# A change to a kernel

A Trainium2 kernel in Tile for eight cores. Each change is traced through the code before it is run; then its result is given, and at the end why.

## The inputs

From the reference program:

~~~python
kernel_name = 'mk_sandwich_d1_jaxref_r8_2fe901'
~~~

The reference program's inputs, by name, type and shape, before any split over the cores:

~~~text
L0_attn_x: bfloat16 [1, 2048, 128]
L0_attn_Wq: bfloat16 [128, 128]
L0_attn_Wk: bfloat16 [128, 128]
L0_attn_Wv: bfloat16 [128, 128]
L0_attn_gq: bfloat16 [8]
L0_attn_gk: bfloat16 [8]
L0_attn_Wo: bfloat16 [128, 128]
L0_attn_bo: bfloat16 [128]
L0_attn_ln_w: bfloat16 [128]
L0_attn_ln_b: bfloat16 [128]
L0_ffn_ln_gamma: bfloat16 [128]
L0_ffn_ln_beta: bfloat16 [128]
L0_ffn_router_w: bfloat16 [128, 8]
L0_ffn_gate_up_w: bfloat16 [8, 128, 1024]
L0_ffn_down_w: bfloat16 [8, 512, 128]
L0_ffn_shared_gate_up_w: bfloat16 [128, 256]
L0_ffn_shared_down_w: bfloat16 [128, 128]
~~~

## The kernel

This version passes the check below. Lines that stand in the diff are not repeated here, as marked.

~~~python
import math
import numpy as np
import concourse.bass as bass
import concourse.tile as tile
from concourse import mybir
F32 = mybir.dt.float32
BF16 = mybir.dt.bfloat16
F16 = mybir.dt.float16
ACT = mybir.ActivationFunctionType
ALU = mybir.AluOpType
AX = mybir.AxisListType
NCORES = 8
D = 128
H = 16
HD = 8
TOK = 256
NT = TOK // 128
THRESH = 0.29514
SHARP = 15.0
EPS = 1e-5
E = 8
F = 512
FC = F // 128
SIG10 = 1.0 / (1.0 + math.exp(-10.0))
SIGM10 = 1.0 / (1.0 + math.exp(10.0))
ALL = [list(range(NCORES))]
GROUPS = [(0, 0, 64), (0, 64, 64), (1, 0, 64), (1, 64, 32), (1, 96, 32)]
SLOTS = 4
def input_shard_spec():
    return {"L0_attn_x": (None, ("core_a", "core_b", "hbm"), None)}
def kernel(tc, ins, outs):
    nc = tc.nc
    out = outs[0]
    pid = nc.vector.partition_id()
    NG = len(GROUPS)
    eye = np.eye(128, dtype=np.float16)
    hm = np.zeros((128, H, 32), np.float16)
    for p in range(128):
        hm[p, p // HD, :] = 1.0
    rep = np.zeros((128, 128), np.float16)
    for p in range(128):
        rep[p % HD, p] = 1.0
    iot = np.tile(np.arange(E, dtype=np.float16), (128, 1))
    eye_d = nc.inline_tensor(eye, name="eye_table")
    c16_d = nc.inline_tensor(np.concatenate([rep, hm.reshape(128, -1), iot], axis=1), name="c16_table")
    with (
        tc.sbuf_pool(name="const", bufs=1) as cst,
        tc.sbuf_pool(name="work", bufs=2) as wk,
        tc.sbuf_pool(name="sig", bufs=4) as sgp,
# ... lines 50 to 69 stand in the diff
        g8 = cst.tile([HD, 2], BF16, name="g8")
        nc.gpsimd.dma_start(out=g8[:, 0:1], in_=ins["L0_attn_gq"][:].rearrange("(p o) -> p o", o=1))
        nc.gpsimd.dma_start(out=g8[:, 1:2], in_=ins["L0_attn_gk"][:].rearrange("(p o) -> p o", o=1))
        mhalf = cst.tile([128, 1], F32, name="mhalf")
# ... lines 74 to 79 stand in the diff
        for n in range(NT):
            nc.vector.bn_stats(out=st[:, n, :], in_=x_sb[:, n, :])
        for n in range(NT):
            nc.vector.bn_aggr(out=mv[:, n, :], in_=st[:, n, :])
        for n in range(NT):
            nc.vector.tensor_scalar(out=xch[:, n, :], in0=x_sb[:, n, :], scalar1=mv[:, n, 0:1], scalar2=None, op0=ALU.subtract)
        va = wk.tile([128, 2, NT], F32, name="va")
        nc.vector.tensor_scalar(out=va[:, 1, :], in0=mv[:, :, 1], scalar1=1.0 + EPS, scalar2=EPS * EPS, op0=ALU.mult, op1=ALU.add)
        nc.vector.tensor_scalar(out=va[:, 0, :], in0=mv[:, :, 1], scalar1=EPS, scalar2=None, op0=ALU.add)
        sd = wk.tile([128, 2, NT], F32, name="sd")
        nc.scalar.activation(out=sd[:], in_=va[:], func=ACT.Sqrt)
        xT_ps = ps_s.tile([128, NT, 128], F16, name="xT_ps", tag="s")
        xT = wk.tile([128, NT, 128], F16, name="xT")
# ... lines 93 to 118 stand in the diff
        rn = wk.tile([128, NT, 2 * H], F32, name="rn")
        qkh = wk.tile([128, NT, 2 * H, HD], F16, name="qkh")
        dummy = wk.tile([128, 1], F32, name="dummy")
        qmg = [cst.tile([128, H, m], F16, name=f"qm{g}") for g, (n, p0, m) in enumerate(GROUPS)]
        def make_qm(g, h0, h1):
            n, p0, m = GROUPS[g]
            a = m // 32
            nc.vector.tensor_tensor(
                out=qmg[g][:, h0:h1, :].rearrange("p h (a q) -> p h a q", q=32),
                in0=qT[:, n * 128 + p0 : n * 128 + p0 + m].rearrange("p (o a q) -> p o a q", o=1, q=32).to_broadcast([128, h1 - h0, a, 32]),
# ... lines 129 to 153 stand in the diff
                scalar=lim12[:, n : n + 1],
                in1=qk_ps[:, n, 0 : 2 * D].rearrange("p (h d) -> p h d", d=HD),
# ... lines 156 to 190 stand in the diff
            t = cst.tile(shape, dt, name=name)
            later(nc.sync.dma_start(out=t[:], in_=src))
            return t
        hpms = sorted({128 // m for _, _, m in GROUPS})
        wor = {}
        for hpm in hpms:
            wt = cst.tile([128 // hpm, hpm, D], BF16, name=f"wor{hpm}")
            for i in range(H // hpm):
                later(
                    nc.sync.dma_start(
                        out=wt[i * HD : (i + 1) * HD, :, :],
                        in_=ins["L0_attn_Wo"][i * hpm * HD : (i + 1) * hpm * HD, :].rearrange("(hh d) o -> d hh o", hh=hpm),
                    )
                )
            wor[hpm] = wt
        bob = load([128, D], ins["L0_attn_bo"][:].partition_broadcast(128), "bob")
        gbb = cst.tile([128, 2], BF16, name="gbb")
        later(nc.sync.dma_start(out=gbb[:, 0:1], in_=ins["L0_ffn_ln_gamma"][:].rearrange("(p o) -> p o", o=1)))
        later(nc.sync.dma_start(out=gbb[:, 1:2], in_=ins["L0_ffn_ln_beta"][:].rearrange("(p o) -> p o", o=1)))
        rw = load([128, E], ins["L0_ffn_router_w"][:, :], "rw")
        sgu = load([128, 256], ins["L0_ffn_shared_gate_up_w"][:, :], "sgu")
        sdn = load([128, D], ins["L0_ffn_shared_down_w"][:, :], "sdn")
        guw = cst.tile([128, E, 2 * F], BF16, name="guw")
        dnw = cst.tile([128, E, FC, D], BF16, name="dnw")
# ... lines 215 to 292 stand in the diff
                    out=cg[hh * m : (hh + 1) * m, :].rearrange("p (i d) -> p i d", d=HD),
                    in_=acc[hh * m : (hh + 1) * m, g % SLOTS, :].rearrange("p (i hh d) -> p hh i d", hh=hpm, d=HD)[:, hh],
                )
            if g + SLOTS < NG:
                nc.vector.memset(acc[:, g % SLOTS, :], 0.0)
            yield
            cT_ps = ps_m.tile([128, 128], F16, name="cT_ps", tag="m")
            nc.tensor.transpose(cT_ps[:m, :], cg[:], ident)
            cT = wk.tile([128, hpm, m], F16, name="cT", tag="cT")
            nc.vector.tensor_tensor(out=cT[:m], in0=cT_ps[:m, :].rearrange("p (a b) -> p a b", a=hpm), in1=gTg[g][:], op=ALU.mult)
            yield
            a_ps = ps_m.tile([128, D], F32, name="a_ps", tag="m")
            for hh in range(hpm):
                nc.tensor.matmul(a_ps[P, :], lhsT=cT[:m, hh, :], rhs=wog[hpm][:, hh, :], start=hh == 0, stop=hh == hpm - 1)
            a = wk.tile([128, D], F32, name="a", tag="a")
            nc.vector.tensor_tensor(out=a[P], in0=a_ps[P, :], in1=boc[P], op=ALU.add)
            yield
            s = wk.tile([128, 2], F32, name="s12", tag="s12")
            junk = wk.tile([128, 2, D], F32, name="junk", tag="junk")
            nc.vector.scalar_tensor_tensor(out=junk[P, 0], in0=a[P], scalar=1.0 / D, in1=a[P], op0=ALU.mult, op1=ALU.mult, accum_out=s[P, 0:1])
            nc.vector.scalar_tensor_tensor(out=junk[P, 1], in0=a[P], scalar=2.0 / D, in1=xc[P, n, :], op0=ALU.mult, op1=ALU.mult, accum_out=s[P, 1:2])
            v1 = wk.tile([128, 1], F32, name="v1", tag="v1")
            nc.gpsimd.tensor_scalar(out=v1[P], in0=s[P, 0:1], scalar1=1.0, scalar2=EPS, op0=ALU.mult, op1=ALU.add)
            r1 = wk.tile([128, 1], F32, name="r1", tag="r1")
            nc.gpsimd.tensor_tensor(out=r1[P], in0=v1[P], in1=mhalf[P], op=ALU.pow)
            yield
            v2 = wk.tile([128, 2], F32, name="v2", tag="v2")
            nc.vector.scalar_tensor_tensor(out=v2[P, 0:1], in0=s[P, 0:1], scalar=r1[P], in1=s[P, 1:2], op0=ALU.mult, op1=ALU.add)
            nc.vector.scalar_tensor_tensor(out=v2[P, 1:2], in0=v2[P, 0:1], scalar=r1[P], in1=mv[P, n, 1:2], op0=ALU.mult, op1=ALU.add)
            r2 = wk.tile([128, 2], F32, name="r2", tag="r2")
            nc.gpsimd.tensor_scalar(out=r2[P, 0:1], in0=v2[P, 1:2], scalar1=1.0 + EPS, scalar2=EPS * EPS, op0=ALU.mult, op1=ALU.add)
            nc.gpsimd.tensor_tensor(out=r2[P, 1:2], in0=r2[P, 0:1], in1=mhalf[P], op=ALU.pow)
            x1c = wk.tile([128, D], F32, name="x1c", tag="x1c")
            nc.vector.scalar_tensor_tensor(out=x1c[P], in0=a[P], scalar=r1[P], in1=xc[P, n, :], op0=ALU.mult, op1=ALU.add)
            yield
            xb = wk.tile([128, D], F16, name="xb", tag="xb")
            nc.vector.tensor_scalar(out=xb[P], in0=x1c[P], scalar1=r2[P, 1:2], scalar2=None, op0=ALU.mult)
            yield
            bT_ps = ps_m.tile([128, 128], F16, name="bT_ps", tag="m")
            nc.tensor.transpose(bT_ps[:, :m], xb[P], ident[P, p0 : p0 + m])
            bT = wk.tile([128, 128], F16, name="bT", tag="bT")
            nc.vector.tensor_scalar(out=bT[:, :m], in0=bT_ps[:, :m], scalar1=gbb[:, 0:1], scalar2=gbb[:, 1:2], op0=ALU.mult, op1=ALU.add)
            yield
            combT = wk.tile([128, E, 128], F16, name="bTc", tag="bTc")
            def gate_mm(gu, es):
                nf = FC if es[0] < E else 1
                for k, e in enumerate(es):
                    for f in range(nf):
                        lw = guw[:, e, f * 128 : (f + 1) * 128] if e < E else sgu[:, 0:128]
                        o = (k * nf + f) * m
                        nc.tensor.matmul(gu[:, 0, o : o + m], lhsT=lw, rhs=bT[:, :m], start=True, stop=True)
            def up_mm(gu, es):
                nf = FC if es[0] < E else 1
                for k, e in enumerate(es):
                    for f in range(nf):
                        lw = guw[:, e, F + f * 128 : F + (f + 1) * 128] if e < E else sgu[:, 128:256]
                        o = (k * nf + f) * m
                        nc.tensor.matmul(gu[:, 1, o : o + m], lhsT=lw, rhs=combT[:, e, :m] if e < E else bT[:, :m], start=True, stop=True)
            def sig_part(gu, w):
                sgm = wk.tile([128, 512], F16, name="sgm", tag="sgm")
                nc.scalar.activation(out=sgm[:, :w], in_=gu[:, 0, :w], func=ACT.Sigmoid)
                nc.vector.tensor_scalar(out=sgm[:, :w], in0=sgm[:, :w], scalar1=SIGM10, scalar2=None, op0=ALU.max)
                b = wk.tile([128, 512], F16, name="b", tag="b")
                nc.vector.scalar_tensor_tensor(out=b[:, :w], in0=gu[:, 0, :w], scalar=-10.0, in1=sgm[:, :w], op0=ALU.max, op1=ALU.mult)
                return b
            def h_part(gu, b, w):
                h = wk.tile([128, 512], BF16, name="h", tag="h", bufs=4)
                nc.vector.scalar_tensor_tensor(out=h[:, :w], in0=b[:, :w], scalar=10.0 * SIG10, in1=gu[:, 1, :w], op0=ALU.min, op1=ALU.mult)
                return h
            def router():
                l_ps = ps_m.tile([128, E], F32, name="l_ps", tag="m")
                nc.tensor.matmul(l_ps[P], lhsT=bT[:, :m], rhs=rw[:], start=True, stop=True)
                mx = wk.tile([128, 8], F32, name="mx", tag="mx")
# ... lines 366 to 376 stand in the diff
                comb = wk.tile([128, E], F16, name="comb", tag="comb")
                nc.vector.tensor_tensor(out=comb[P], in0=cm[P, 0], in1=cm[P, 1], op=ALU.add)
                dg = wk.tile([128, E, 128], F16, name="dg", tag="dg")
                nc.vector.tensor_tensor(
                    out=dg[P, :, :m],
                    in0=comb[P].unsqueeze(2).to_broadcast([m, E, m]),
                    in1=ident[P, p0 : p0 + m].rearrange("p (o q) -> p o q", o=1).to_broadcast([m, E, m]),
                    op=ALU.mult,
                )
                return dg
            def spread(dg):
                cb = ps_m.tile([128, 512], F32, name="cb", tag="m")
                cbv = cb[:, : E * m].rearrange("p (e q) -> p e q", e=E)
                nc.tensor.matmul(cbv, lhsT=ones[P, :], rhs=dg[P, :, :m], start=True, stop=True)
                nc.vector.tensor_tensor(
                    out=combT[:, :, :m],
                    in0=cbv,
                    in1=bT[:, :m].rearrange("p (o q) -> p o q", o=1).to_broadcast([128, E, m]),
                    op=ALU.mult,
                )
            be = 128 // m
            batches = [[E]] + [list(range(i, i + be)) for i in range(0, E, be)]
            ffn = None
            bursts = []
            pend_y = []
            def y_burst():
                nonlocal ffn
                mm = []
                for es, h in pend_y:
                    nf = FC if es[0] < E else 1
                    for k, e in enumerate(es):
                        for f in range(nf):
                            o = (k * nf + f) * m
                            mm.append((h[:, o : o + m], dnw[:, e, f, :] if e < E else sdn[:]))
                pend_y.clear()
                y = ps_m.tile([128, D], F32, name="y_ps", tag="m")
                for i, (l, r) in enumerate(mm):
                    nc.tensor.matmul(y[P, :], lhsT=l, rhs=r, start=i == 0, stop=i == len(mm) - 1)
                new = wk.tile([128, D], F32, name="ffn", tag="ffn", bufs=3)
                if ffn is None:
                    nc.vector.tensor_copy(out=new[P], in_=y[P, :])
                else:
# ... lines 419 to 425 stand in the diff
                gate_mm(gu, es)
# ... lines 427 to 441 stand in the diff
            nc.vector.bn_stats(out=st6[P], in_=ffn[P])
            m2 = wk.tile([128, 2], F32, name="m2", tag="m2")
            nc.vector.bn_aggr(out=m2[P], in_=st6[P])
            r3 = wk.tile([128, 2], F32, name="r3", tag="r3")
            nc.gpsimd.tensor_scalar(out=r3[P, 0:1], in0=m2[P, 1:2], scalar1=1.0, scalar2=EPS, op0=ALU.mult, op1=ALU.add)
            nc.gpsimd.tensor_tensor(out=r3[P, 1:2], in0=r3[P, 0:1], in1=mhalf[P], op=ALU.pow)
            xr = wk.tile([128, D], F32, name="xr", tag="xr")
            nc.vector.tensor_scalar(out=xr[P], in0=x1c[P], scalar1=mv[P, n, 0:1], scalar2=None, op0=ALU.add)
            yield
            z = wk.tile([128, D], F32, name="z", tag="z")
            nc.vector.tensor_scalar(out=z[P], in0=ffn[P], scalar1=m2[P, 0:1], scalar2=r3[P, 1:2], op0=ALU.subtract, op1=ALU.mult)
            nc.vector.tensor_tensor(out=fin[P, n, :], in0=z[P], in1=xr[P], op=ALU.add)
            yield
            if not tail:
                yield
            ev = evs[g]
# ... lines 458 to 490 stand in the diff
~~~

## The check

Each version is built for the chip and then run in the instruction-level simulator with its race detector on. The run must end, and the outputs must be finite and agree with the reference within bounds. A version can fail by a data race, a semaphore race, a deadlock, NaN or inf, wrong values, a read of memory that it has not written, or a refusal by the build. The simulator fills memory that was never written with NaN and refuses most reads of bytes that still belong to an earlier tile. Tile gives a tile its slot at its first write; tiles of one tag take their slots in the order in which the code first writes them, while other ready work may be reordered; a deadlock over slots is found when the kernel is built.

## Change 1, to the kernel above

~~~diff
--- before.py
+++ after.py
@@ -50,20 +50,21 @@
         tc.psum_pool(name="ps_s", bufs=3) as ps_s,
         tc.psum_pool(name="ps_m", bufs=1) as ps_m,
         tc.sbuf_pool(name="gath", bufs=1) as gp,
+        tc.manual_schedule(engines={mybir.EngineType.PE, mybir.EngineType.Activation, mybir.EngineType.DVE, mybir.EngineType.Pool}),
     ):
         x_sb = cst.tile([128, NT, D], BF16, name="x_sb")
         nc.sync.dma_start(out=x_sb[:], in_=ins["L0_attn_x"][0].rearrange("(n p) d -> p n d", p=128))
         ident = cst.tile([128, 128], F16, name="ident")
         nc.scalar.dma_start(out=ident[:], in_=eye_d[:])
+        wall = cst.tile([128, 3, D], BF16, name="wall")
+        nc.sync.dma_start(out=wall[:, 1, :], in_=ins["L0_attn_Wk"][:, :])
+        nc.scalar.dma_start(out=wall[:, 0, :], in_=ins["L0_attn_Wq"][:, :])
         lnwb = cst.tile([128, 2], BF16, name="lnwb")
         nc.sync.dma_start(out=lnwb[:, 0:1], in_=ins["L0_attn_ln_w"][:].rearrange("(p o) -> p o", o=1))
-        wall = cst.tile([128, 3, D], BF16, name="wall")
-        nc.scalar.dma_start(out=wall[:, 1, :], in_=ins["L0_attn_Wk"][:, :])
         nc.sync.dma_start(out=lnwb[:, 1:2], in_=ins["L0_attn_ln_b"][:].rearrange("(p o) -> p o", o=1))
-        nc.scalar.dma_start(out=wall[:, 0, :], in_=ins["L0_attn_Wq"][:, :])
-        nc.sync.dma_start(out=wall[:, 2, :], in_=ins["L0_attn_Wv"][:, :])
         consts = cst.tile([128, 128 + H * 32 + E], F16, name="consts")
         nc.sync.dma_start(out=consts[:], in_=c16_d[:])
+        nc.sync.dma_start(out=wall[:, 2, :], in_=ins["L0_attn_Wv"][:, :])
         rep_t = consts[0:HD, 0:128]
         hmask = consts[:, 128 : 128 + H * 32].rearrange("p (h q) -> p h q", h=H)
         iota = consts[:, 128 + H * 32 :]
@@ -74,6 +75,14 @@
         nc.gpsimd.memset(mhalf[:], -0.5)
         ones = cst.tile([128, 128], F16, name="ones")
         nc.gpsimd.memset(ones[:], 1.0)
+        mine = gp.tile([128, 2 * TOK], F16, name="mine")
+        every = gp.tile([128, NCORES, 2 * TOK], F16, name="every")
+        fin = gp.tile([128, NT, D], BF16, name="fin")
+        evs = [gp.tile([m, NCORES, D], BF16, name=f"ev{g}") for g, (n, p0, m) in enumerate(GROUPS)]
+        ccm = tc.collective(replica_groups=ALL, shared_outs=[every[:]] + [e[:] for e in evs], sems=1 + NG)
+        cc = ccm.__enter__()
+        warm = wk.tile([128, 1], F32, name="warm")
+        nc.scalar.activation(out=warm[:], in_=ones[:, 0:1], func=ACT.Sqrt)
         st = wk.tile([128, NT, 6], F32, name="st")
         mv = cst.tile([128, NT, 2], F32, name="mv")
         xch = wk.tile([128, NT, D], F16, name="xch")
@@ -93,26 +102,30 @@
         xTs = wk.tile([128, NT, 128], F16, name="xTs")
         for n in range(NT):
             nc.tensor.transpose(xT_ps[:, n, :], xch[:, n, :], ident[:])
+        for n in range(NT):
             nc.vector.tensor_scalar(out=xTs[:, n, :], in0=xT_ps[:, n, :], scalar1=lnwb[:, 0:1], scalar2=None, op0=ALU.mult)
-        sdh = wk.tile([128, NT], F16, name="sdh")
-        nc.vector.tensor_copy(out=sdh[:], in_=sd[:, 1, :])
+            if n == 0:
+                sdh = wk.tile([128, NT], F16, name="sdh")
+                nc.vector.tensor_copy(out=sdh[:], in_=sd[:, 1, :])
         sdT_ps = ps_m.tile([1, NT, 128], F16, name="sdT_ps", tag="m")
         for n in range(NT):
             nc.tensor.transpose(sdT_ps[:, n, :], sdh[:, n : n + 1], ident[:])
         sdT = wk.tile([1, NT, 128], F16, name="sdT")
         nc.vector.tensor_copy(out=sdT[:], in_=sdT_ps[:])
         bq_ps = ps_m.tile([1, 2 * D], F32, name="bq_ps", tag="acc")
+        qk_ps = ps_s.tile([128, NT, 512], F32, name="qk_ps", tag="s")
+        nc.tensor.matmul(qk_ps[:, 0, 0 : 2 * D], lhsT=xTs[:, 0, :], rhs=wall[:, 0:2, :], start=True, stop=False)
         nc.tensor.matmul(bq_ps[:], lhsT=lnwb[:, 1:2], rhs=wall[:, 0:2, :], start=True, stop=True)
+        nc.tensor.matmul(qk_ps[:, 1, 0 : 2 * D], lhsT=xTs[:, 1, :], rhs=wall[:, 0:2, :], start=True, stop=False)
         bq = wk.tile([1, 2 * D], F16, name="bq")
         nc.scalar.copy(out=bq[:], in_=bq_ps[:])
-        nc.scalar.copy(out=xT[:], in_=xT_ps[:])
+        for n in range(NT):
+            nc.tensor.matmul(qk_ps[:, n, 0 : 2 * D], lhsT=sdT[:, n, :], rhs=bq[:], start=False, stop=True)
         rs = cst.tile([128, 2, NT], F32, name="rs")
         nc.vector.reciprocal(out=rs[:], in_=sd[:])
         lim12 = wk.tile([128, NT], F32, name="lim12")
         nc.vector.tensor_scalar(out=lim12[:], in0=rs[:, 1, :], scalar1=1e12, scalar2=None, op0=ALU.mult)
-        mine = gp.tile([128, 2 * TOK], F16, name="mine")
         qT = cst.tile([128, TOK], F16, name="qT")
-        qk_ps = ps_s.tile([128, NT, 512], F32, name="qk_ps", tag="s")
         sq = wk.tile([128, NT, 2 * H, HD], F32, name="sq")
         ss = wk.tile([128, NT, 2 * H], F32, name="ss")
         nrm = wk.tile([128, NT, 2 * H], F32, name="nrm")
@@ -129,25 +142,10 @@
                 in1=hmask[:, h0:h1, :].unsqueeze(2).to_broadcast([128, h1 - h0, a, 32]),
                 op=ALU.mult,
             )
-        gcol_ps = ps_m.tile([128, 2], F32, name="gcol_ps", tag="acc")
-        nc.tensor.matmul(gcol_ps[:], lhsT=rep_t, rhs=g8[:], start=True, stop=True)
-        gcol = cst.tile([128, 2], F32, name="gcol")
-        nc.scalar.copy(out=gcol[:], in_=gcol_ps[:])
-        bd = cst.tile([128, 2, H, HD], F16, name="bd")
-        for t in (1, 0):
-            nc.gpsimd.tensor_scalar(out=bd[:, t], in0=hmask[:, :, 0:HD], scalar1=gcol[:, t : t + 1], scalar2=None, op0=ALU.mult)
-        for n in range(NT):
-            nc.tensor.matmul(qk_ps[:, n, 0 : 2 * D], lhsT=xTs[:, n, :], rhs=wall[:, 0:2, :], start=True, stop=False)
-            nc.tensor.matmul(qk_ps[:, n, 0 : 2 * D], lhsT=sdT[:, n, :], rhs=bq[:], start=False, stop=True)
         gk_ps = ps_s.tile([128, NT, D], F32, name="gk_ps", tag="s")
         v_sb = wk.tile([128, NT, D], F32, name="v_sb")
-        for n in range(NT):
-            nc.scalar.activation(out=sq[:, n].rearrange("p a b -> p (a b)"), in_=qk_ps[:, n, 0 : 2 * D], func=ACT.Square)
-            nc.vector.tensor_reduce(out=ss[:, n, :], in_=sq[:, n], axis=AX.X, op=ALU.add)
-            nc.scalar.activation(out=nrm[:, n, :], in_=ss[:, n, :], func=ACT.Sqrt)
-            if n == NT - 1:
-                nc.scalar.activation(out=dummy[:], in_=nrm[:, n, 0:1], func=ACT.Sigmoid)
-            nc.vector.reciprocal(out=rn[:, n, :], in_=nrm[:, n, :])
+        bd = cst.tile([128, 2, H, HD], F16, name="bd")
+        def l2_scale(n):
             nc.vector.scalar_tensor_tensor(
                 out=qkh[:, n],
                 in0=rn[:, n, :].unsqueeze(2).to_broadcast([128, 2 * H, HD]),
@@ -156,35 +154,105 @@
                 op0=ALU.min,
                 op1=ALU.mult,
             )
+        def l2_transpose(n):
             qkT_ps = ps_m.tile([128, 2, 128], F16, name="qkT_ps", tag="m")
             for t in (0, 1):
                 nc.tensor.transpose(qkT_ps[:, t, :], qkh[:, n, t * H : (t + 1) * H, :].rearrange("p h d -> p (h d)"), ident[:])
+            return qkT_ps
+        def l2_copy(n, qkT_ps):
             nc.vector.tensor_copy(out=qT[:, n * 128 : (n + 1) * 128], in_=qkT_ps[:, 0, :])
             nc.vector.tensor_copy(out=mine[:, n * 128 : (n + 1) * 128], in_=qkT_ps[:, 1, :])
-            if n == 0:
-                make_qm(0, 0, 8)
-                make_qm(0, 8, 16)
+        for n in range(NT):
+            nc.scalar.activation(out=sq[:, n].rearrange("p a b -> p (a b)"), in_=qk_ps[:, n, 0 : 2 * D], func=ACT.Square)
+            nc.vector.tensor_reduce(out=ss[:, n, :], in_=sq[:, n], axis=AX.X, op=ALU.add)
+        for n in range(NT):
+            nc.scalar.activation(out=nrm[:, n, :], in_=ss[:, n, :], func=ACT.Sqrt)
+        nc.scalar.activation(out=dummy[:], in_=nrm[:, NT - 1, 0:1], func=ACT.Sigmoid)
+        nc.scalar.copy(out=xT[:], in_=xT_ps[:])
+        nc.vector.reciprocal(out=rn[:, 0, :], in_=nrm[:, 0, :])
+        l2_scale(0)
+        gcol_ps = ps_m.tile([128, 2], F32, name="gcol_ps", tag="acc")
+        nc.tensor.matmul(gcol_ps[:], lhsT=rep_t, rhs=g8[:], start=True, stop=True)
+        gcol = cst.tile([128, 2], F32, name="gcol")
+        t0_ps = l2_transpose(0)
+        nc.vector.reciprocal(out=rn[:, 1, :], in_=nrm[:, 1, :])
+        l2_copy(0, t0_ps)
+        make_qm(0, 0, 8)
+        make_qm(0, 8, 16)
+        l2_scale(1)
+        nc.vector.tensor_copy(out=gcol[:], in_=gcol_ps[:])
+        for t in (1, 0):
+            nc.vector.tensor_scalar(out=bd[:, t], in0=hmask[:, :, 0:HD], scalar1=gcol[:, t : t + 1], scalar2=None, op0=ALU.mult)
+        flags = {"started": False}
+        accs = {}
+        kv = [mine] + [None] * (NCORES - 1)
+        def unit_list(g, js):
+            m = GROUPS[g][2]
+            kts = [(j, n) for j in js for n in range(NT)]
+            cols = [(j, n, c) for j, n in kts for c in range(0, H * m, 512)]
+            return [(g, cols[i : i + 2]) for i in range(0, len(cols), 2)]
+        def emit_s(u):
+            g, cols = u
+            ps = ps_s.tile([128, 2, 512], F32, name="s_ps", tag="s")
+            q = qmg[g][:].rearrange("p h q -> p (h q)")
+            for k, (j, n, c) in enumerate(cols):
+                nc.tensor.matmul(ps[:, k, :], lhsT=kv[j][:, n * 128 : (n + 1) * 128], rhs=q[:, c : c + 512], start=True, stop=True)
+            sg = sgp.tile([128, 2, 512], F16, name="sg")
+            nc.scalar.activation(out=sg[:], in_=ps[:], func=ACT.Sigmoid, bias=-SHARP * THRESH, scale=SHARP)
+            return sg
+        def emit_av(u, sg):
+            g, cols = u
+            m = GROUPS[g][2]
+            w = HD * (128 // m)
+            acc = accs["acc"]
+            for k, (j, n, c) in enumerate(cols):
+                for b in range(4):
+                    i = c // 128 + b
+                    nc.tensor.matmul(
+                        acc[:, g % SLOTS, i * w : (i + 1) * w],
+                        lhsT=sg[:, k, b * 128 : (b + 1) * 128],
+                        rhs=kv[j][:, TOK + n * 128 + i * w : TOK + n * 128 + (i + 1) * w],
+                        start=not flags["started"],
+                        stop=True,
+                        skip_group_check=True,
+                    )
+                    flags["started"] = True
+        EARLY = 2
+        sched = []
+        for g in range(EARLY):
+            sched += [(u, False) for u in unit_list(g, [0])]
+        NEARLY = len(sched)
+        for g in range(NG):
+            us = unit_list(g, range(0 if g >= EARLY else 1, NCORES))
+            sched += [(u, i == len(us) - 1) for i, u in enumerate(us)]
+        pend = []
+        def push_s(i):
+            u, last = sched[i]
+            pend.append((u, emit_s(u), last))
         for n in range(NT):
             nc.tensor.matmul(qk_ps[:, n, 2 * D : 3 * D], lhsT=xT[:, n, :], rhs=wall[:, 2, :], start=True, stop=True)
+        t1_ps = l2_transpose(1)
+        push_s(0)
+        l2_copy(1, t1_ps)
+        for n in range(NT):
             nc.vector.tensor_scalar(out=v_sb[:, n, :], in0=qk_ps[:, n, 2 * D : 3 * D], scalar1=rs[:, 0, n : n + 1], scalar2=None, op0=ALU.mult)
         for n in range(NT):
             nc.tensor.matmul(gk_ps[:, n, :], lhsT=mine[:, n * 128 : (n + 1) * 128], rhs=bd[:, 1].rearrange("p h d -> p (h d)"), start=True, stop=True)
         nc.vector.tensor_tensor(out=mine[:, TOK:], in0=gk_ps[:].rearrange("p n d -> p (n d)"), in1=v_sb[:].rearrange("p n d -> p (n d)"), op=ALU.mult)
-        every = gp.tile([128, NCORES, 2 * TOK], F16, name="every")
-        fin = gp.tile([128, NT, D], BF16, name="fin")
-        evs = [gp.tile([m, NCORES, D], BF16, name=f"ev{g}") for g, (n, p0, m) in enumerate(GROUPS)]
-        ccm = tc.collective(replica_groups=ALL, shared_outs=[every[:]] + [e[:] for e in evs], sems=1 + NG)
-        cc = ccm.__enter__()
         inc = cc.remote_dma_broadcast_einops(every[:], mine[:], remote_sem=cc.sems[0], repeat="R p f -> S p R f")
         cc.wait_inc(cc.sems[0], inc, acquire=[every[:]])
-        for g in range(1, NG):
-            make_qm(g, 0, H)
-        kv = [mine]
+        accs["acc"] = ps_m.tile([128, SLOTS, D], F32, name="acc", tag="acc")
+        make_qm(1, 0, H)
+        for i in range(1, NEARLY):
+            push_s(i)
+            if len(pend) > 2:
+                pu, psg, pl = pend.pop(0)
+                emit_av(pu, psg)
         last_copy = None
         for j in range(1, NCORES):
             t = cst.tile([128, 2 * TOK], F16, name=f"kv{j}")
             last_copy = nc.vector.tensor_copy(out=t[:], in_=every[:, bass.ds((pid + j) % NCORES, 1), :].rearrange("p o f -> p (o f)"))
-            kv.append(t)
+            kv[j] = t
         def later(d):
             tc.add_manual_dep(d.ins, last_copy.ins.name, mybir.DependencyInfo(mybir.DependencyClass.Sync, mybir.DependencyReason.DATA), reason="after the gather")
         def load(shape, src, name, dt=BF16):
@@ -215,78 +283,53 @@
         for e in range(E):
             later(nc.sync.dma_start(out=guw[:, e, :], in_=ins["L0_ffn_gate_up_w"][e]))
             later(nc.sync.dma_start(out=dnw[:, e, :, :], in_=ins["L0_ffn_down_w"][e].rearrange("(c p) d -> p c d", p=128)))
-        wog = {}
-        for hpm in hpms:
-            p = 128 // hpm
-            wom = wk.tile([128, hpm], F32, name="wom", tag=f"wom{hpm}")
-            nc.vector.tensor_reduce(out=wom[:p], in_=wor[hpm][:], axis=AX.X, op=ALU.add)
-            nc.vector.tensor_scalar(out=wom[:p], in0=wom[:p], scalar1=1.0 / D, scalar2=None, op0=ALU.mult)
-            wt = cst.tile([p, hpm, D], F16, name=f"wog{hpm}")
-            nc.vector.tensor_tensor(out=wt[:], in0=wor[hpm][:], in1=wom[:p].unsqueeze(2).to_broadcast([p, hpm, D]), op=ALU.subtract)
-            wog[hpm] = wt
-        bom = wk.tile([128, 1], F32, name="bom")
-        nc.vector.tensor_reduce(out=bom[:], in_=bob[:], axis=AX.X, op=ALU.add)
-        nc.vector.tensor_scalar(out=bom[:], in0=bom[:], scalar1=1.0 / D, scalar2=None, op0=ALU.mult)
+        wog, bdp, gTg = {}, {}, []
+        xc = cst.tile([128, NT, D], F32, name="xc")
         boc = cst.tile([128, D], F32, name="boc")
-        nc.vector.tensor_scalar(out=boc[:], in0=bob[:], scalar1=bom[:], scalar2=None, op0=ALU.subtract)
-        xc = cst.tile([128, NT, D], F32, name="xc")
-        for n in range(NT):
-            nc.vector.tensor_scalar(out=xc[:, n, :], in0=x_sb[:, n, :], scalar1=mv[:, n, 0:1], scalar2=None, op0=ALU.subtract)
-        bdp = {}
-        for hpm in hpms:
-            bdp[hpm] = cst.tile([128, hpm, H // hpm, HD], F16, name=f"bdp{hpm}")
-            nc.vector.tensor_copy(out=bdp[hpm][:], in_=bd[:, 0].rearrange("p (i hh) d -> p hh i d", hh=hpm))
-        gTg = []
-        for g, (n, p0, m) in enumerate(GROUPS):
-            hpm = 128 // m
-            gt_ps = ps_m.tile([128, 128], F32, name="gt_ps", tag="m")
-            gT = cst.tile([m, hpm, m], F32, name=f"gT{g}")
-            for hh in range(hpm):
-                nc.tensor.matmul(
-                    gt_ps[:m, hh * m : (hh + 1) * m],
-                    lhsT=bdp[hpm][:, hh].rearrange("p i d -> p (i d)"),
-                    rhs=qT[:, n * 128 + p0 : n * 128 + p0 + m],
-                    start=True,
-                    stop=True,
-                )
-            nc.vector.tensor_copy(out=gT[:].rearrange("p a b -> p (a b)"), in_=gt_ps[:m, :])
-            gTg.append(gT)
-        acc = ps_m.tile([128, SLOTS, D], F32, name="acc", tag="acc")
-        flags = {"started": False}
-        def unit_list(g, js):
-            m = GROUPS[g][2]
-            kts = [(j, n) for j in js for n in range(NT)]
-            cols = [(j, n, c) for j, n in kts for c in range(0, H * m, 512)]
-            return [(g, cols[i : i + 2]) for i in range(0, len(cols), 2)]
-        def emit_s(u):
-            g, cols = u
-            ps = ps_s.tile([128, 2, 512], F32, name="s_ps", tag="s")
-            q = qmg[g][:].rearrange("p h q -> p (h q)")
-            for k, (j, n, c) in enumerate(cols):
-                nc.tensor.matmul(ps[:, k, :], lhsT=kv[j][:, n * 128 : (n + 1) * 128], rhs=q[:, c : c + 512], start=True, stop=True)
-            sg = sgp.tile([128, 2, 512], F16, name="sg")
-            nc.scalar.activation(out=sg[:], in_=ps[:], func=ACT.Sigmoid, bias=-SHARP * THRESH, scale=SHARP)
-            return sg
-        def emit_av(u, sg):
-            g, cols = u
-            m = GROUPS[g][2]
-            w = HD * (128 // m)
-            for k, (j, n, c) in enumerate(cols):
-                for b in range(4):
-                    i = c // 128 + b
+        def setup():
+            yield
+            for n in range(NT):
+                nc.vector.tensor_scalar(out=xc[:, n, :], in0=x_sb[:, n, :], scalar1=mv[:, n, 0:1], scalar2=None, op0=ALU.subtract)
+            for hpm in hpms:
+                bdp[hpm] = cst.tile([128, hpm, H // hpm, HD], F16, name=f"bdp{hpm}")
+                nc.vector.tensor_copy(out=bdp[hpm][:], in_=bd[:, 0].rearrange("p (i hh) d -> p hh i d", hh=hpm))
+            yield
+            for g, (n, p0, m) in enumerate(GROUPS):
+                yield
+                hpm = 128 // m
+                if g >= EARLY:
+                    make_qm(g, 0, H)
+                gt_ps = ps_m.tile([128, 128], F32, name="gt_ps", tag="m")
+                gT = cst.tile([m, hpm, m], F32, name=f"gT{g}")
+                for hh in range(hpm):
                     nc.tensor.matmul(
-                        acc[:, g % SLOTS, i * w : (i + 1) * w],
-                        lhsT=sg[:, k, b * 128 : (b + 1) * 128],
-                        rhs=kv[j][:, TOK + n * 128 + i * w : TOK + n * 128 + (i + 1) * w],
-                        start=not flags["started"],
+                        gt_ps[:m, hh * m : (hh + 1) * m],
+                        lhsT=bdp[hpm][:, hh].rearrange("p i d -> p (i d)"),
+                        rhs=qT[:, n * 128 + p0 : n * 128 + p0 + m],
+                        start=True,
                         stop=True,
-                        skip_group_check=True,
                     )
-                    flags["started"] = True
+                nc.vector.tensor_copy(out=gT[:].rearrange("p a b -> p (a b)"), in_=gt_ps[:m, :])
+                gTg.append(gT)
+            for _ in range(4):
+                yield
+            for hpm in hpms:
+                p = 128 // hpm
+                wom = wk.tile([128, hpm], F32, name="wom", tag=f"wom{hpm}")
+                nc.vector.tensor_reduce(out=wom[:p], in_=wor[hpm][:], axis=AX.X, op=ALU.add)
+                nc.vector.tensor_scalar(out=wom[:p], in0=wom[:p], scalar1=1.0 / D, scalar2=None, op0=ALU.mult)
+                wt = cst.tile([p, hpm, D], F16, name=f"wog{hpm}")
+                nc.vector.tensor_tensor(out=wt[:], in0=wor[hpm][:], in1=wom[:p].unsqueeze(2).to_broadcast([p, hpm, D]), op=ALU.subtract)
+                wog[hpm] = wt
+            bom = wk.tile([128, 1], F32, name="bom")
+            nc.vector.tensor_reduce(out=bom[:], in_=bob[:], axis=AX.X, op=ALU.add)
+            nc.vector.tensor_scalar(out=bom[:], in0=bom[:], scalar1=1.0 / D, scalar2=None, op0=ALU.mult)
+            nc.vector.tensor_scalar(out=boc[:], in0=bob[:], scalar1=bom[:], scalar2=None, op0=ALU.subtract)
         def rest(g, tail):
             n, p0, m = GROUPS[g]
             hpm = 128 // m
             P = slice(p0, p0 + m)
+            acc = accs["acc"]
             cg = wk.tile([128, m], F16, name="cg", tag="cg")
             for hh in range(hpm):
                 nc.vector.tensor_copy(
@@ -366,11 +409,13 @@
                 nc.vector.max(out=mx[P], in_=l_ps[P])
                 ix = wk.tile([128, 8], mybir.dt.uint32, name="ix", tag="ix")
                 nc.vector.max_index(out=ix[P], in_max=mx[P], in_values=l_ps[P])
+                ixf = wk.tile([128, 2], F32, name="ixf", tag="ixf")
+                nc.vector.tensor_copy(out=ixf[P], in_=ix[P, 0:2])
+                return mx, ixf
+            def router_weights(mx, ixf):
                 w2 = wk.tile([128, 2], F32, name="w2", tag="w2")
                 nc.scalar.activation(out=w2[P, 0:1], in_=mx[P, 1:2], func=ACT.Sigmoid, bias=mx[P, 0:1], scale=-1.0)
                 nc.scalar.activation(out=w2[P, 1:2], in_=mx[P, 0:1], func=ACT.Sigmoid, bias=mx[P, 1:2], scale=-1.0)
-                ixf = wk.tile([128, 2], F32, name="ixf", tag="ixf")
-                nc.vector.tensor_copy(out=ixf[P], in_=ix[P, 0:2])
                 cm = wk.tile([128, 2, E], F32, name="cm", tag="cm")
                 for i in range(2):
                     nc.vector.tensor_scalar(out=cm[P, i], in0=iota[P], scalar1=ixf[P, i : i + 1], scalar2=w2[P, i : i + 1], op0=ALU.is_equal, op1=ALU.mult)
@@ -419,7 +464,11 @@
                     nc.vector.tensor_tensor(out=new[P], in0=y[P, :], in1=ffn[P], op=ALU.add)
                 ffn = new
             nmm = 0
-            dg = router()
+            rt = router()
+            yield
+            dg = router_weights(*rt)
+            yield
+            ready = []
             for i, es in enumerate(batches):
                 w = len(es) * (FC if es[0] < E else 1) * m
                 gu = ps_s.tile([128, 2, 512], F32, name="gu_ps", tag="s")
@@ -427,15 +476,14 @@
                 if i == 1:
                     spread(dg)
                 up_mm(gu, es)
-                b = sig_part(gu, w)
-                yield
-                h = h_part(gu, b, w)
-                yield
                 if nmm >= 16:
                     y_burst()
                     nmm = 0
-                pend_y.append((es, h))
+                b = sig_part(gu, w)
+                pend_y.append((es, h_part(gu, b, w)))
                 nmm += w // m
+                yield
+                yield
             y_burst()
             yield
             st6 = wk.tile([128, 6], F32, name="st6", tag="st6")
@@ -458,33 +506,23 @@
             k = cc.remote_dma_broadcast_einops(ev[:], fin[P, n, :], remote_sem=cc.sems[1 + g], repeat="R p f -> S p R f")
             cc.wait_inc(cc.sems[1 + g], k, acquire=[ev[:]])
             nc.sync.dma_start(out=out[0].rearrange("(r t) d -> t r d", r=NCORES)[n * 128 + p0 : n * 128 + p0 + m], in_=ev[:])
-        sched = []
-        EARLY = 2
-        for g in range(EARLY):
-            sched += [(u, False) for u in unit_list(g, [0])]
-        for g in range(NG):
-            us = unit_list(g, range(0 if g >= EARLY else 1, NCORES))
-            sched += [(u, i == len(us) - 1) for i, u in enumerate(us)]
-        running = []
+        running = [setup()]
         def step():
             for r in list(running):
                 if next(r, "end") == "end":
                     running.remove(r)
-        pend = []
-        for ui, (u, last) in enumerate(sched):
-            pend.append((u, emit_s(u), last))
-            if len(pend) > 2:
-                pu, psg, pl = pend.pop(0)
-                emit_av(pu, psg)
-                if pl:
-                    running.append(rest(pu[0], pu[0] == NG - 1))
-            step()
-            if u[0] >= NG - 1:
-                step()
-        for pu, psg, pl in pend:
+        def pop_av():
+            pu, psg, pl = pend.pop(0)
             emit_av(pu, psg)
             if pl:
                 running.append(rest(pu[0], pu[0] == NG - 1))
+        for i in range(NEARLY, len(sched)):
+            push_s(i)
+            if len(pend) > 2:
+                pop_av()
+            step()
+        while pend:
+            pop_av()
         while running:
             step()
         ccm.__exit__(None, None, None)
~~~

### Trace

1. The hunks, in order.
   - Setup: enters `tc.manual_schedule(...)` for PE, Activation, DVE and Pool, and reorders DMAs into `wall`, `lnwb` and `consts`.
   - Collective: `mine`, `every`, `fin`, `evs` and `ccm.__enter__()` move up. A `warm` activation is added.
   - Projection: transposes of `xT_ps` are split from their readers, the `qk_ps` matmuls move up around `bq_ps`, and `xT` is copied later.
   - L2 part: split into `l2_scale`, `l2_transpose` and `l2_copy`. `gcol` and `bd` move to DVE.
   - Attention: unit helpers move up, four early units run around the gather, `kv` is prefilled with None, and `acc` goes through `accs`.
   - Setup work becomes the generator `setup()`, with `make_qm` for g >= 2 inside it.
   - `rest`: the router is split by a yield, and each batch does all its work and then yields twice.
   - Main loop: one `step()` per unit. The extra step under `u[0] >= NG - 1` is gone.

2. `warm` reads `ones[:, 0:1]`, which `nc.gpsimd.memset(ones[:], 1.0)` filled above it. Its own output is never read, so it closes. `sdh` reads `sd[:, 1, :]` after the Sqrt that writes it.

3. Does the early `qk_ps` group lose its partial sum? `qk_ps[:, 0, :]` and `qk_ps[:, 1, :]` are 512 fp32 each, so two banks. Each gets one `start=True` and then the `sdT`/`bq` matmul with `start=False`. `bq_ps` sits under tag "acc", another bank. The V matmul's `start=True` into columns 256:384 comes after columns 0:256 were completed. The Trainium skill's PSUM page says such a start clears bits and leaves the data, and both `l2_scale` calls stand ahead of it, so they read intact sums.

4. Tag "s" has 3 slots of 2 banks, first written as `xT_ps`, `qk_ps`, `s_ps` of unit 0, `gk_ps`, then `s_ps` of unit 1. `gk_ps` needs the slot of `xT_ps`, whose last reader, `nc.scalar.copy(out=xT[:], in_=xT_ps[:])`, stands earlier on ACT and feeds the V matmuls ahead of it. Unit 1 needs the slot of `qk_ps` or unit 0, and the readers of both stand earlier. Tags "m" and "acc" have one slot each: `bq_ps`, `gcol_ps`, `acc` follow one another, each read before the next is written. Banks: 6 + 1 + 1 = 8. No cycle here.

5. Unit 0 is `[(0,0,0),(0,0,512)]`, so it reads `mine[:, 0:128]`, written by `l2_copy(0)`, and `qmg[0]`, written by two `make_qm` calls. Unit 1 reads `mine[:, 128:256]`, written by `l2_copy(1)` before it. `emit_av` reads `mine[:, TOK:]` after the product that writes it. Only j = 0 is used before `kv[j] = t`.

6. `bd` on DVE: F16 input, F32 pointer scalar `gcol`, all in SBUF, both starting at partition 0. Legal; `gcol` is written by the copy directly above.

7. Does `setup()` write its tiles in time? Its call 2 makes `xc` and `bdp`, calls 4 to 8 the five `gT` (with `make_qm` 2, 3, 4 in calls 6, 7, 8), and call 12 makes `wog` and `boc`. With t = 0 the first trip of the main loop, call k falls at t = k - 1, so all is written by t = 11. Group 2's first unit comes at t = 28. The first `rest` starts later than t = 11 as well (step 8).

8. Positions in `sched`: early 0-3; group 0 has 14 columns-by-two units, 4-17; group 1, 18-31; group 2 has 16 units, 32-47; group 3 has 8, 48-55; group 4 has 8, 56-63. The early loop leaves positions 2 and 3 in `pend`, so trip t pops position t + 2. `rest(0)` therefore starts at t = 15, `rest(1)` at 29, `rest(2)` at 45, `rest(3)` at 53. The loop ends at t = 59 having popped 61; the drain pops 62 and 63, and `rest(4)` takes its first segment in the first later step, t = 60.

9. Segments of `rest`, counted by yields: 1 `cg`, 2 `cT`, 3 `a`, 4 `s12`, 5 `v2` and `x1c`, 6 `xb`, 7 `bT`, 8 router, 9 weights. Batches follow at 10, 12, 14 and so on. For m = 64, `be` = 2 gives 5 batches, at 10 to 18, then segment 20 is `y_burst` and segment 21 holds `xr`. For m = 32 there are 3 batches, and `xr` falls in segment 17.

10. Three `rest` generators overlap at the end; do the two slots per `wk` tag suffice? Take `x1c = wk.tile([128, D], F32, name="x1c", tag="x1c")` in a pool of `bufs=2`. It is written in segment 5 and last read by `nc.vector.tensor_scalar(out=xr[P], in0=x1c[P], ...)`.
    - `rest(0)`: written t = 19, last read 35. `rest(1)`: written 33, last read 49.
    - `rest(2)`: written 49, last read t = 65.
    - `rest(3)`: written 57, last read t = 69.
    - `rest(4)`: written t = 64.
    At t = 64 both slots belong to `rest(2)` and `rest(3)`. The nearest release is the `xr` of `rest(2)`, one step later.

11. Can that `xr` overtake? Both the write of `x1c` and `xr` are `nc.vector` instructions, and DVE is in the `manual_schedule` set, so its order is the written one. The write of `x1c` for group 4 waits for a slot which only a later DVE instruction frees. Before the change DVE was not pinned, so ready work could pass the waiting write; the removed extra `step()` also drove `rest(2)` ahead during group 4's units. Neither remains.

12. Other tags at that point: `bT` of `rest(2)` is last read by batch 4 at t = 62, and `rest(4)` writes its own at t = 66; `ffn` has 3 slots and `h` has 4. These close. The `x1c` cycle is independent of timing on the chip: it follows from written order and slot count alone. Everything earlier (PSUM slots, early units, `setup`) closes, so the forecast is a slot deadlock over tag "x1c" between groups 2 and 4, met at the build. The one premise is that `manual_schedule` keeps the written order on DVE.

Verdict before the run: it deadlocks (chance of passing: 10 in 100).

### Result

The version deadlocked.

~~~text
concourse.bass_interp.DeadlockException: Deadlock detected!
Tile x1c_1963 (needed by I-1964, InstTensorScalarPtr from kernel.py::369) is waiting for a slot of tag 'x1c' (without tag= or offset=, a tile's tag is its name) of pool 'work' (bufs=2); all of that tag's slots are held by x1c_1496, x1c_1700.
If the tiles on a line above must be live at the same time, raise bufs= for their tag or give some of them another tag.
Core 0, ins I-1966, InstBNStats from kernel.py::490 deadlocked waiting for instruction I-1964, InstTensorScalarPtr from kernel.py::369 to start in instruction I-1966
Core 0, ins I-1968, InstBNStatsAggregate from kernel.py::492 deadlocked waiting for instruction I-1966, InstBNStats from kernel.py::490 to complete in instruction I-1968
Core 0, ins I-1970, InstTensorScalarPtr from kernel.py::494 deadlocked waiting for instruction I-1968, InstBNStatsAggregate from kernel.py::492 to complete in instruction I-1970
Core 0, ins I-1971, InstTensorTensor from kernel.py::495 deadlocked waiting for instruction I-1970, InstTensorScalarPtr from kernel.py::494 to complete in instruction I-1971
Core 0, ins I-1973, InstTensorScalarPtr from kernel.py::497 deadlocked waiting for instruction I-1968, InstBNStatsAggregate from kernel.py::492 to start in instruction I-1973
Core 0, ins I-1975, InstTensorScalarPtr from kernel.py::372 deadlocked waiting for instruction I-1964, InstTensorScalarPtr from kernel.py::369 to complete in instruction I-1975
Core 0, ins I-1975, InstTensorScalarPtr from kernel.py::372 deadlocked waiting for instruction I-1973, InstTensorScalarPtr from kernel.py::497 to start in instruction I-1975
Core 0, ins I-1977, InstTensorScalarPtr from kernel.py::500 deadlocked waiting for instruction I-1968, InstBNStatsAggregate from kernel.py::492 to complete in instruction I-1977
Core 0, ins I-1977, InstTensorScalarPtr from kernel.py::500 deadlocked waiting for instruction I-1971, InstTensorTensor from kernel.py::495 to complete in instruction I-1977
[cut]
~~~

## Trying a fix

Steps 8 to 11 found this. Tile x1c_1963, written by I-1964, is group 4's; x1c_1496 and x1c_1700 are those of groups 2 and 3 in the two slots of `work`. I-1966 opens the segment whose `xr` would free one. A repair can supply a third slot for tag 'x1c'.

~~~diff
--- before.py
+++ after.py
@@ -366,5 +366,5 @@
             nc.gpsimd.tensor_scalar(out=r2[P, 0:1], in0=v2[P, 1:2], scalar1=1.0 + EPS, scalar2=EPS * EPS, op0=ALU.mult, op1=ALU.add)
             nc.gpsimd.tensor_tensor(out=r2[P, 1:2], in0=r2[P, 0:1], in1=mhalf[P], op=ALU.pow)
-            x1c = wk.tile([128, D], F32, name="x1c", tag="x1c")
+            x1c = wk.tile([128, D], F32, name="x1c", tag="x1c", bufs=3)
             nc.vector.scalar_tensor_tensor(out=x1c[P], in0=a[P], scalar=r1[P], in1=xc[P, n, :], op0=ALU.mult, op1=ALU.add)
             yield
~~~

At most three `x1c` tiles overlap, at t = 64 to 65, and group 4's is the last, so its write no longer needs a later `xr`. By the same count `bT`, `dg`, `bTc`, `h` and `ffn` stay within their slots. The third slot takes 512 bytes per partition, a small addition. The remaining risk is a race or wrong value in the reordered gather or left-out lines, which the deadlock hid. Chance of passing: 87 in 100.

The patched version passed the check.

The run confirms that a third slot ends the deadlock and that nothing behind it fails the check; the patched version was not run on a chip. The patch cures the fault for the check and adds no order. It gives up no overlap and no part of the change, only 512 bytes per partition. The code shows no other tag short of a slot. That the two holders are groups 2 and 3 remains a recount.

## Why change 1 failed

The deciding rule, written order on a pinned engine against the slot count, comes from the code and the message.

The old kernel had the same two-slot line. There `xr` of an m = 64 group fell in segment 19, and an extra `step()` ran during group 4's units. So group 2's `xr` was written at unit 61, before group 4's `rest` began after the loop: the release already stood ahead of the write that needed the slot.

On a chip. The build stops while the instructions are being ordered, so no program exists and nothing reaches a chip.

The trace in hindsight. The forecast of the trace was right, by the right cause. Steps 8 to 11 decided it, and their counts for the changed version hold; step 11's look back at the old kernel is off. The patched version bears the slot count out.

Step 11 rested on a premise that step 12 admits, that `manual_schedule` keeps DVE's written order. I-1966 waiting for I-1964 "to start" settles it. Step 11 credits the old kernel to ready work passing a waiting write, but its written order had no such wait. The removed extra `step()` and the two segments added to an m = 64 group put group 4's write ahead of group 2's release. The message does not name groups; that they are 2, 3 and 4 follows from the recount.

To carry over. When a change pins an engine to written order and overlaps generators, count for each tag how many tiles are live in written order at each write, and, where they outnumber the slots, check that the release neither stands later on the same engine than the write that waits for it nor depends on an instruction that does.
